# A change to a kernel

A Trainium2 kernel in raw Bass. Each change is traced through the code before it is run; then its result is given, and at the end why.

## The inputs

The reference program's inputs, by name, type and shape:

~~~text
x: float32 [4, 512, 512]
ctx_1024: float32 [4, 1601, 256]
pos_1xS: int32 [1, 512]
mask_BxS_ik0: int32 [4, 512]
L0_xattn_W_mem: float32 [512, 256]
L0_xattn_W_gate: float32 [512, 1024]
L0_xattn_b_gate: float32 [512]
L0_xattn_norm_w: float32 [512]
L1_xattn_ln_in_w: float32 [512]
L1_xattn_ln_post_attn_w: float32 [512]
L1_xattn_ln_post_cross_w: float32 [512]
L1_xattn_v_qkv: float32 [512, 1536]
L1_xattn_l_qkv: float32 [512, 1536]
L1_xattn_v_dense: float32 [512, 512]
L1_xattn_l_dense: float32 [512, 512]
L1_xattn_cq_w: float32 [512, 256]
L1_xattn_ckv_w: float32 [256, 512]
L1_xattn_cdense_w: float32 [256, 512]
L1_xattn_v_gate: float32 [512, 1376]
L1_xattn_v_up: float32 [512, 1376]
L1_xattn_v_down: float32 [1376, 512]
L1_xattn_l_gate: float32 [512, 1376]
L1_xattn_l_up: float32 [512, 1376]
L1_xattn_l_down: float32 [1376, 512]
~~~

## The kernel

This version passes the check below. Parts that the changes do not touch are left out, as marked.

~~~python
import concourse.bass as bass
from concourse import mybir
from contextlib import ExitStack
B, S, D = 4, 512, 512
KEYS, E = 1601, 256
P = 128
DT, ET, ST = D // P, E // P, S // P
KT = -(-KEYS // P)
KEY_TILES = [(i * P, min(P, KEYS - i * P)) for i in range(KT)]
KEY_BANKS = [(i * S, min(S, KEYS - i * S)) for i in range(-(-KEYS // S))]
KPAD = KEYS + KEYS % 2
NH, HD, CHD = 16, 32, 16
# ... lines 13 to 18 left out
def program(nc, t, out):
# ... lines 20 to 24 left out
    ones_d = scratch("ones_rows", [NH // 2, KPAD])
    k_heads_d = scratch("cross_k_by_part", [B, 2, ET * P, KPAD])
    q_heads_d = scratch("cross_q_by_part", [B, 2, ET * P, S])
    sums_d, shift_d = scratch("sums_by_head", [2, 4, S]), scratch("shift_by_head", [2, 4 * ST, P])
    inverse_d = scratch("inverse_sums", [2, P, NH // 4 * ST])
    v_heads_d = scratch("cross_v_by_group", [B, NH // 4, P, KT, 4, CHD + 1])
    w12_d = scratch("w_mem_gate", [E, D])
    h_d = scratch("stream_after_attention", [B, P, DT, S])
    qs_d, ks_d = scratch("self_q_by_part", [B, 2, D, S]), scratch("self_k_by_part", [B, 2, D, S])
    vs_d = scratch("self_v_by_group", [B, NH // 4, P, ST, P])
    att_d = scratch("self_rows_by_batch", [B, P, NH // 4, S])
    gated_d = scratch("stream_after_gate", [B, P, DT, S])
    early_d = scratch("early_v_by_batch", [B, 1, 1], i32)
    keep_d = scratch("keep_expert_by_token", [2, B, S])
    with ExitStack() as keep:
# ... lines 40 to 63 left out
        def stage(names):
            ctx = ExitStack()
            sems = [ctx.enter_context(nc.semaphore(n)) for n in names.split()]
            return ctx, sems
        ctx, sems = stage("s_one s_const s_st s_pos s_hot s_tab s_w s_ms s_wm s_w12 s_w12c")
        s_one, s_const, s_st, s_pos, s_hot, s_tab, s_w, s_ms, s_wm, s_w12, s_w12c = sems
        with ctx:
# ... lines 71 to 79 left out
            with nc.Block() as block:
                @block.sync
                def _(sp):
# ... lines 83 to 89 left out
                    sp.wait_ge(s_one, 1)
                    sp.dma_start(ones_d, ones_big[:, :]).then_inc(s_st, 16)
# ... lines 92 to 103 left out
                def _(dve):
# ... lines 105 to 108 left out
                    nc.vector.memset(ones_big[:, :], 1.0).then_inc(s_one, 1)
# ... lines 110 to 112 left out
                    nc.vector.tensor_scalar(wrap[:, :], posf[:, :], 0.0, float(S), ALU.is_lt, ALU.mult).then_inc(s_hot, 1)
# ... lines 114 to 120 left out
                    nc.vector.tensor_scalar(neg_ident[:, :], ident[:, :], -1.0, None, ALU.mult)
# ... lines 122 to 128 left out
                    nc.vector.tensor_tensor(out=w_both[:, :], in0=cols[:, 0, :], in1=cols[:, 1, :], op=ALU.mult)
# ... lines 130 to 155 left out
        def split_w(dve, n, s_loaded, s_high, s_split, s_used, rows=P, width=512):
            raw, hi, lo = (x[0:rows, n % k, 0:width] for x, k in ((w_raw, RAW), (w_hi, SPLIT), (w_lo, SPLIT)))
            dve.wait_ge(s_loaded[n % RAW], 16 * (n // RAW + 1))
            if n >= SPLIT:
                dve.wait_ge(s_used, n - SPLIT + 1)
# ... lines 161 to 175 left out
        def memory_attention(b, early, cn, xh, xl, early_v):
            NB = len(KEY_BANKS)
            NU = DT + ET * NB
# ... lines 179 to 187 left out
            with ctx:
# ... lines 189 to 194 left out
                shift = sb("shift", [P, ST, P], f32r, ctx=ctx)
# ... lines 196 to 204 left out
                with nc.Block() as block:
# ... lines 206 to 248 left out
                    def _(dve):
# ... lines 250 to 261 left out
                        for q in range(ST):
# ... lines 263 to 267 left out
                            nc.vector.tensor_scalar(shift[:, q, :], neg_ident[:, :], row_max[:, q:q + 1], None,
                                                    ALU.mult).then_inc(s["s_dg"], 1)
# ... lines 270 to 273 left out
                        nc.vector.tensor_tensor(out=keep_expert[:, 1, 0:S - 1], in0=one[:, 0:S - 1], in1=one[:, 1:S],
                                                op=ALU.mult).then_inc(s["s_k"], 1)
                        dve.wait_ge(s["s_k"], 3)
                        nc.vector.tensor_scalar(keep_expert[:, 0, :], keep_expert[:, 1, :], -1.0, 1.0, ALU.mult, ALU.add)
# ... lines 278 to 284 left out
                        nc.vector.reciprocal(rq[:, :], ps[:, 7, 0:ST]).then_inc(s["s_cn"], 1)
# ... lines 286 to 289 left out
                        for e in range(ET):
                            nc.vector.tensor_tensor(out=tmp[:, e, :], in0=unscaled[:, e, :], in1=ps[:, 6, :], op=ALU.mult)\
# ... lines 292 to 302 left out
                    def _(pe):
# ... lines 304 to 326 left out
                        def scores(kt):
# ... lines 328 to 331 left out
                            nc.tensor.matmul(bank, ones_r[:, 0:kn], shift[:, :, :].rearrange("p a n -> p (a n)"),
# ... lines 333 to 371 left out
        class Norm:
# ... lines 373 to 404 left out
            def apply(self, dve):
                s, rs, outs, full = self.s, self.rs, self.outs, self.full
                dve.wait_ge(s["s_ex"], 1)
                if self.NS == 2:
                    nc.vector.tensor_tensor(out=self.sums2[:, :], in0=rs[0], in1=rs[0], op=ALU.mult).then_inc(s["s_rs"], 1)
                    dve.wait_ge(s["s_ss"], 2)
                    dve.wait_ge(s["s_rs"], 1)
                    nc.vector.tensor_tensor(out=self.sums2[:, :], in0=self.sums2[:, :], in1=ps[:, self.bank + 1, :],
                                            op=ALU.mult).then_inc(s["s_rs"], 1)
                    for k in range(DT):
                        nc.vector.scalar_tensor_tensor(out=h[:, k, :], in0=h[:, k, :], scalar=cols[:, 0, k:k + 1],
                                                       in1=rs[0], op0=ALU.mult, op1=ALU.mult).then_inc(s["s_nh"], 1)
# ... lines 417 to 419 left out
                if len(outs) == 2:
                    for e in range(2):
                        nc.vector.tensor_tensor(out=self.kept[:, e, :], in0=rs[-1], in1=keep_expert[:, e, :],
                                                op=ALU.mult).then_inc(s["s_kp"], 1)
# ... lines 424 to 426 left out
                for n in range(len(tiles) + 1):
                    if n < len(tiles):
# ... lines 429 to 431 left out
                        nc.vector.scalar_tensor_tensor(out=full[:, n % 2, :], in0=h[:, k, :],
                                                       scalar=cols[:, self.w, k:k + 1], in1=by[e],
                                                       op0=ALU.mult, op1=ALU.mult).then_inc(s["s_n"], 1)
# ... lines 435 to 440 left out
        STACK = 3 * HD
        def gate_qkv(b, early, cn, early_v):
            names = ("s_c s_b s_eg s_g s_x s_xh s_xl s_sq s_sum s_ss s_rs s_tab s_h s_qf s_rot s_t1 s_rp s_rh s_rl s_rc s_rcc "
                     "s_vn s_up " + WSEMS)
# ... lines 445 to 453 left out
            with ctx:
# ... lines 455 to 465 left out
                with nc.Block() as block:
                    @block.sync
                    def _(sp):
                        for n in range(3 * G):
                            g, e, k = n // G, n % G // DT, n % DT
                            load_w(sp, n, weights[e][k * P:(k + 1) * P, g * D:(g + 1) * D], wl, s["s_ws"])
                            if n == RAW - 1:
                                sp.dma_start(keep_d[:, b, :].rearrange("e (a n) -> a e n", a=1), keep_expert[0:1, :, :])\
                                    .then_inc(s["s_up"], 16)
                                sp.dma_start(early_d[b], early_v[:, :]).then_inc(s["s_up"], 16)
                        sp.wait_ge(s["s_h"], DT)
                        sp.dma_start(gated_d[b], h[:, :, :]).then_inc(s["s_up"], 16)
                        for c in range(2 * DT):
                            dst, k = qs_d if c < DT else ks_d, c % DT
                            for part, rows, ready in ((0, hi, "s_rh"), (1, lo, "s_rl")):
                                sp.wait_ge(s[ready], c + 1)
                                sp.dma_start(dst[b, part, k * P:(k + 1) * P, :], rows[c].bitcast(f32)).then_inc(s["s_up"], 16)
                        sp.wait_ge(s["s_vn"], ST)
                        for g in range(NH // 4):
                            sp.dma_start(vs_d[b, g], v_nat[:, :, g * P:(g + 1) * P]).then_inc(s["s_up"], 16)
                        sp.wait_ge(s["s_up"], 16 * (3 + 4 * DT + NH // 4))
# ... lines 487 to 523 left out
                    def _(pool):
# ... lines 525 to 531 left out
                        for c in range(2 * DT):
# ... lines 533 to 537 left out
                            nc.gpsimd.tensor_tensor(out=t1[:, c % 2, :], in0=plain[:, c, :], in1=cos_r, op=ALU.mult)\
                                .then_inc(s["s_t1"], 1)
                    @block.vector
                    def _(dve):
# ... lines 542 to 548 left out
                        def fuse(j):
                            dve.wait_ge(s["s_eg"], j + 1)
                            dve.wait_ge(s["s_b"], j + 1)
                            nc.vector.tensor_tensor(out=eg[:, j, :], in0=eg[:, j, :], in1=ps[:, MC_BANKS[j], :], op=ALU.mult)\
# ... lines 553 to 556 left out
                        def mask_x(n):
# ... lines 558 to 562 left out
                            nc.vector.scalar_tensor_tensor(out=full[:, n % 2, :], in0=h[:, k, :], scalar=w_both[:, k:k + 1],
                                                           in1=keep_expert[:, e, :], op0=ALU.mult, op1=ALU.mult).then_inc(s["s_x"], 1)
# ... lines 565 to 569 left out
                        def second_sums():
                            dve.wait_ge(s["s_rs"], 2)
                            nc.vector.tensor_tensor(out=rs1[:, :], in0=rs0[:, :], in1=rs0[:, :], op=ALU.mult).then_inc(s["s_tab"], 1)
                            dve.wait_ge(s["s_ss"], 2)
                            dve.wait_ge(s["s_tab"], 1)
                            nc.vector.tensor_tensor(out=rs1[:, :], in0=rs1[:, :], in1=ps[:, bank[1], :], op=ALU.mult)\
                                .then_inc(s["s_tab"], 1)
                        def tables():
                            dve.wait_ge(s["s_rs"], 4)
                            nc.vector.tensor_tensor(out=rs1[:, :], in0=rs1[:, :], in1=rs0[:, :], op=ALU.mult).then_inc(s["s_tab"], 1)
                            dve.wait_ge(s["s_tab"], 3)
                            nc.vector.tensor_tensor(out=cos_r, in0=cos_t[:, :], in1=rs1[:, :], op=ALU.mult).then_inc(s["s_tab"], 1)
                            nc.vector.tensor_tensor(out=sin_r, in0=sin_t[:, :], in1=rs1[:, :], op=ALU.mult).then_inc(s["s_tab"], 1)
# ... lines 583 to 607 left out
                        for k in range(DT):
                            nc.vector.scalar_tensor_tensor(out=h[:, k, :], in0=h[:, k, :], scalar=cols[:, 0, k:k + 1],
                                                           in1=rs0[:, :], op0=ALU.mult, op1=ALU.mult).then_inc(s["s_h"], 1)
                        for n in range(2 * G, 2 * G + 2):
                            split(n)
                        for c in range(2 * DT + 1):
                            if c < 2 * DT:
# ... lines 615 to 617 left out
                                nc.vector.tensor_tensor(out=t2[:, c % 2, :], in0=ps[:, GATE_BANKS[c % 4], :], in1=sin_r,
                                                        op=ALU.mult).then_inc(s["s_rp"], 1)
# ... lines 620 to 700 left out
                                project(n, t0)
                        for_v_tokens(early_v, run)
                clear(sems)
        def self_side_work(groups, steps, maxima, lead):
            feed = [("max", 0, i) for i in range(maxima)] + [("turn", 0)]
            for g in range(1, groups):
                units = [("max", g, i) for i in range(maxima)]
                feed += units[:2] + [("turn", g - 1)] * (g > 1) + units[2:]
            feed.append(("turn", groups - 1))
            first = maxima + 1 + lead
            start, feed, given, by_step = feed[:first], feed[first:], 0, []
            for v in range(groups * steps):
                g, i = divmod(v, steps)
                now = [("flip", g - 1)] if g and i == 8 else []
                due = -(-(v + 1) * (maxima + 1) // steps)
                while feed and given < due:
# ... lines 717 to 728 stand in the diff
            GB, SCALE = NH // 4, float(HD) ** -0.5
            NG = B * GB
            max_units = [(0, 0, 4), (1, 0, 2), (1, 2, 2)] + [(q, j, 1) for q in (2, 3) for j in range(4)]
            score_units = [(kt, j, 1) for kt in (0, 1) for j in range(4)] + [(2, 0, 2), (2, 2, 2), (3, 0, 4)]
            NU = len(score_units)
            ends = {i: kt for i, (kt, j, n) in enumerate(score_units) if j + n == 4}
            start, by_step = self_side_work(NG, NU, len(max_units), 8)
            order = start + [o for now in by_step for o in now]
            banked = [o for o in order if o[0] in ("max", "turn")]
            place = {o: n for n, o in enumerate(banked)}
            VALUES, SUMS, SCORES = 3, 4, 5
            with ctx:
                k_r, q_r = sb("k_ring", [P, RING * 4, S], f32r, ctx=ctx), sb("q_ring", [P, RING * 4, S], f32r, ctx=ctx)
                v_r = sb("v_ring", [P, RING, ST, P], ctx=ctx)
                row_max = sb("row_max_s", [P, 2, 4, ST], ctx=ctx)
                shift = sb("shift_s", [4 * ST, 2, P], f32r, ctx=ctx)
                pT = sb("pT_s", [P, 3, 4, S], ctx=ctx)
                osb, att = sb("osb_s", [P, 2, 2, S], ctx=ctx), sb("att_s", [P, 2, S], ctx=ctx)
                sums, rq = sb("sums_s", [P, 4 * ST], ctx=ctx), sb("rq_s", [P, 4 * ST], ctx=ctx)
                rq_rows = sb("rq_rows_s", [P, S], ctx=ctx)
                def heads_of(bank, n, width):
                    return bank[:, 0:n * width].rearrange("p (j k) -> p j k", j=n)
# ... lines 751 to 759 stand in the diff
                            for ring, src, parts in ((q_r, qs_d, (0, 0, 1)), (k_r, ks_d, (0, 1, 0))):
# ... lines 761 to 778 stand in the diff
                            pool.wait_ge(s["s_ro"], 16 * (2 * g + 1))
                            if g:
                                pool.wait_ge(s["s_rq"], g)
                            pool.dma_start(sums[:, :], sums_d[g % 2].rearrange("j (c n) -> (j c) n", n=4 * ST)).then_inc(s["s_rs"], 16)
                        def scale_rows(g):
                            pool.wait_ge(s["s_rq"], g + 1)
                            pool.dma_start(inverse_d[g % 2], rq[:, :]).then_inc(s["s_ro"], 16)
                            pool.wait_ge(s["s_ro"], 16 * (2 * g + 2))
                            if g:
                                pool.wait_ge(s["s_at"], g)
                            for j in range(4):
                                pool.dma_start(rq_rows[j * HD:(j + 1) * HD, :],
                                               inverse_d[g % 2, j * HD:(j + 1) * HD, :].rearrange("(o c) n -> o (c n)", o=1)
# ... lines 792 to 813 stand in the diff
                            act.wait_ge(s["s_pv"], ST * (g + 1))
                            if g >= 2:
                                act.wait_ge(s["s_at"], g - 1)
                            nc.scalar.activation(osb[:, g % 2, :, :], ps[:, VALUES:SUMS + 1, :], ACT.Copy).then_inc(s["s_ob"], 1)
                        for v in range(NG * NU):
                            g, i = divmod(v, NU)
                            kt, j, n = score_units[i]
                            u, width = g * ST + kt, S - kt * P
                            act.wait_ge(s["s_sc"], v + 1)
                            if u >= 3 and j == 0:
                                act.wait_ge(s["s_pv"], u - 2)
                            nc.scalar.activation(pT[:, u % 3, j:j + n, 0:width], heads_of(ps[:, SCORES + v % 3, :], n, width),
                                                 ACT.Exp, scale=SCALE).then_inc(s["s_exp"], 1)
                            if g and i == 2:
                                keep_sums(g - 1)
                        keep_sums(NG - 1)
                    @block.vector
                    def _(dve):
                        for o in order:
                            g = o[1]
                            if o[0] == "flip":
                                dve.wait_ge(s["s_rs"], 16 * (g + 1))
                                if g:
                                    dve.wait_ge(s["s_ro"], 32 * g)
                                nc.vector.reciprocal(rq[:, :], sums[:, :]).then_inc(s["s_rq"], 1)
                            else:
                                n = place[o]
                                bank = ps[:, n % 3, :]
                                if o[0] == "turn" and g >= 2:
                                    dve.wait_ge(s["s_so"], 16 * (g - 1))
                                dve.wait_ge(s["s_fill"], n + 1)
                                if o[0] == "max":
                                    q, j, heads = max_units[o[2]]
                                    nc.vector.tensor_reduce(out=row_max[:, g % 2, j:j + heads, q],
                                                            in_=heads_of(bank, heads, (q + 1) * P), axis=AX.X, op=ALU.max)\
# ... lines 849 to 854 stand in the diff
                            if o not in place:
                                return
                            n, g = place[o], o[1]
                            bank = ps[:, n % 3, :]
                            if n >= 3:
                                pe.wait_ge(s["s_used"], n - 2)
                            if o[0] == "max":
                                q, j, heads = max_units[o[2]]
                                width, cut, at = (q + 1) * P, slice(q * P, (q + 1) * P), 4 * (g % RING) + j
                                if o[2] == 0:
                                    pe.wait_ge(s_kq[g % RING], 16 * KQ_LOADS * (g // RING + 1))
                                nc.tensor.matmul(heads_of(bank, heads, width)[:, :, cut], ident_b[:, :], mask_qk[:, 0:heads, :],
                                                 start=True, stop=False, skip_group_check=True)
                                for m in range(heads):
                                    last = nc.tensor.matmul(bank[:, m * width:(m + 1) * width], q_r[0:STACK, at + m, cut],
                                                            k_r[0:STACK, at + m, 0:width], start=False, stop=m == heads - 1,
                                                            skip_group_check=True)
                            else:
                                pe.wait_ge(s["s_used"], place["max", g, len(max_units) - 1] + 1)
# ... lines 874 to 877 left out
                        def scores(v):
# ... lines 879 to 882 left out
                            if v == 0:
                                pe.wait_ge(s["s_one"], 16)
                            if i == 0:
                                pe.wait_ge(s["s_sh"], 16 * (g + 1))
# ... lines 887 to 890 left out
                            for m in range(heads):
                                last = nc.tensor.matmul(bank[:, m * width:(m + 1) * width], k_r[0:STACK + 1, at + m, cut],
                                                        q_r[0:STACK + 1, at + m, kt * P:S], start=False, stop=m == heads - 1,
                                                        skip_group_check=True)
                            last.then_inc(s["s_sc"], 1)
                        def values(v):
# ... lines 897 to 902 left out
                            if kt == 0:
                                pe.wait_ge(s_vr[g % RING], 16 * (g // RING + 1))
                                if g:
                                    pe.wait_ge(s["s_ob"], g)
                            for m in range(4):
                                nc.tensor.matmul(ps[m * HD:(m + 1) * HD, VALUES, kt * P:S],
                                                 v_r[:, g % RING, kt, m * HD:(m + 1) * HD], pT[:, u % 3, m, 0:width],
# ... lines 910 to 918 left out
                        for v in range(NG * NU):
                            todo = [o for o in by_step[v] if o in place]
# ... lines 921 to 930 left out
        def add_projection(b, tiles, early_v):
# ... lines 932 to 936 left out
            with ctx:
                att, own = sb("att_in", [P, DT, S], ctx=ctx), sb("own", [P, 2, 2, S], ctx=ctx)
                ah, al = (sb(f"att_{n}", [P, 2, DT, S], f32r, ctx=ctx) for n in ("h", "l"))
                with nc.Block() as block:
                    @block.sync
                    def _(sp):
                        for k in range(DT):
                            sp.dma_start(att[:, k, :], att_d[b, :, k, :]).then_inc(s["s_att"], 16)
# ... lines 945 to 968 left out
                    def _(dve):
                        def mask_rows(n):
# ... lines 971 to 975 left out
                            nc.vector.tensor_tensor(out=own[:, k % 2, e, :], in0=att[:, k, :], in1=keep_expert[:, e, :],
                                                    op=ALU.mult).then_inc(s["s_own"], 1)
# ... lines 978 to 1001 left out
        def cross_projections(b):
            names = "s_c s_th s_tl s_k s_h s_l s_v s_vc s_q s_qh s_ql s_up s_ms " + NORM_SEMS + WSEMS
# ... lines 1004 to 1006 left out
            NB, RING = len(KEY_BANKS), 7
# ... lines 1008 to 1011 left out
            with ctx:
# ... lines 1013 to 1019 left out
                with nc.Block() as block:
                    @block.sync
                    def _(sp):
# ... lines 1023 to 1028 left out
                        sp.dma_start(h_d[b], h[:, :, :]).then_inc(s["s_up"], 16)
                        sp.wait_ge(s["s_vc"], KT)
                        for g in range(NH // 4):
                            sp.dma_start(v_heads_d[b, g], v_aug[:, :, 4 * g:4 * g + 4, :]).then_inc(s["s_up"], 16)
                        for o, i in made[KT:]:
                            if o == "k":
                                c, (k0, kn) = i // NB, KEY_BANKS[i % NB]
                                kn += kn % 2
                                for part, src, ready in ((0, hi, "s_h"), (1, lo, "s_l")):
                                    sp.wait_ge(s[ready], i + 1)
                                    sp.dma_start(k_heads_d[b, part, c * P:(c + 1) * P, k0:k0 + kn],
                                                 src[:, c, k0:k0 + kn].bitcast(f32)).then_inc(s["s_up"], 16)
                            else:
                                for part, src, ready in ((0, q_hi, "s_qh"), (1, q_lo, "s_ql")):
                                    sp.wait_ge(s[ready], i + 1)
                                    sp.dma_start(q_heads_d[b, part, i * P:(i + 1) * P, :], src[:, i, :].bitcast(f32))\
                                        .then_inc(s["s_up"], 16)
                        sp.wait_ge(s["s_up"], 16 * (1 + NH // 4 + 2 * ET * NB + 2 * ET))
# ... lines 1047 to 1139 left out
        def cross_side_work(groups, steps, maxima, lead):
            feed = [("max", 0, i) for i in range(maxima)] + [("turn", 0)]
            for g in range(1, groups):
                units = [("max", g, i) for i in range(maxima)]
                feed += units[:2] + [("turn", g - 1)] * (g > 1) + units[2:]
            feed.append(("turn", groups - 1))
            first = maxima + 1 + lead
            start, feed, given, by_step = feed[:first], feed[first:], 0, []
            for u in range(groups * steps):
                g, kt = divmod(u, steps)
                now = []
                if g and kt == 7:
                    now.append(("flip", g - 1))
                due = -(-(u + 1) * (maxima + 1) // steps)
                while feed and given < due:
                    now.append(feed.pop(0))
                    given += 1
                by_step.append(now)
            early = [("dense", b, j) for b in range(groups // 4 - 1) for j in range(4)]
            by_step.append([("flip", groups - 1)] + early + [("dense", groups // 4 - 1, j) for j in range(4)])
            return start, by_step
        def cross_attention(h_all):
            RING, KQ_LOADS = 3, 12
            names = ("s_zero s_kq0 s_kq1 s_kq2 s_v0 s_v1 s_v2 s_one s_cw s_ch s_cl s_hin s_fill s_used s_rm s_sh s_sc s_exp "
                     "s_pv s_ob s_rs s_rq s_so s_ro s_rb s_at s_ac s_high s_low")
            ctx, sems = stage(names)
            s = dict(zip(names.split(), sems))
            s_kq, s_vr = ([s[f"{n}{i}"] for i in range(RING)] for n in ("s_kq", "s_v"))
            GB, SCALE = NH // 4, float(CHD) ** -0.5
            NG = B * GB
            PAIRS, QUARTERS = 2, len(MAX_STARTS)
            UNITS = PAIRS * ST * QUARTERS
            start, by_step = cross_side_work(NG, KT, UNITS, 12)
            order = start + [o for now in by_step for o in now]
            banked = [o for o in order if o[0] in ("max", "turn", "dense")]
            place = {o: n for n, o in enumerate(banked)}
            with ctx:
                k_r = sb("kx_ring", [P, RING, 2, KPAD], f32r, ctx=ctx)
                q_r = sb("qx_ring", [P, RING, 2, S], f32r, ctx=ctx)
                v_r = sb("vx_ring", [P, RING, KT, 4, CHD + 1], ctx=ctx)
# ... lines 1180 to 1182 left out
                shift = sb("shift_x", [4 * ST, 2, P], ctx=ctx, dt=f32r)
                pT = sb("pT_x", [P, 3, 4, S], ctx=ctx)
                osb, att = sb("osb_x", [P, 2, S], ctx=ctx), sb("att_x", [P, S], ctx=ctx)
                sums, rq = sb("sums_x", [P, 4 * ST], ctx=ctx), sb("rq_x", [P, 4 * ST], ctx=ctx)
                rq_rows = sb("rq_rows", [P, S], ctx=ctx)
                pairs = sb("att_pairs", [P, 2, S], ctx=ctx)
                ah, al = sb("cross_h", [P, NG // 2, S], f32r, ctx=ctx), sb("cross_l", [P, NG // 2, S], f32r, ctx=ctx)
                with nc.Block() as block:
                    @block.sync
                    def _(sp):
                        def load_keys(g):
                            b, i, r0 = g // GB, g % RING, g % GB * 4 * CHD
                            if g >= RING:
                                sp.wait_ge(s["s_sc"], 4 * KT * (g - RING + 1))
                            else:
                                sp.wait_ge(s["s_zero"], 2 * (g + 1))
                            for ring, src in ((q_r, q_heads_d), (k_r, k_heads_d)):
                                for par in range(2):
                                    for r in range(3):
                                        rows = slice(par * STEP + r * CHD, par * STEP + (r + 1) * CHD)
                                        part = src[b, (r // 2 if ring is q_r else r % 2), r0:r0 + 4 * CHD, :]
                                        heads = part.rearrange("(a two r) n -> two r a n", two=2, r=CHD)
                                        sp.dma_start(ring[rows, i, :, :].bitcast(f32), heads[par]).then_inc(s_kq[i], 16)
                        def load_values(g):
                            if g >= RING:
                                sp.wait_ge(s["s_pv"], KT * (g - RING + 1))
                            sp.dma_start(v_r[:, g % RING, :, :, :], v_heads_d[g // GB, g % GB]).then_inc(s_vr[g % RING], 16)
                        load_keys(0)
                        load_keys(1)
                        load_values(0)
                        sp.dma_start(cd[:, 0:ET, :], t["L1_xattn_cdense_w"].rearrange("(a p) n -> p a n", p=P)).then_inc(s["s_cw"], 16)
                        load_values(1)
                        sp.wait_ge(s["s_zero"], 2 * RING)
                        for par in range(2):
                            row = par * STEP + SHIFT
                            sp.dma_start(k_r[row:row + 1, :, :, :].bitcast(f32).rearrange("o i a n -> o (i a) n"),
                                         ones_d[0:2 * RING].rearrange("(o h) n -> o h n", o=1)).then_inc(s["s_one"], 16)
                        for g in range(2, NG):
                            load_keys(g)
                            load_values(g)
                            sp.dma_start(h_all[:, (g - 2) // DT, (g - 2) % DT, :], h_d[(g - 2) // DT, :, (g - 2) % DT, :])\
                                .then_inc(s["s_hin"], 16)
                        for k in range(NG - 2, B * DT):
                            sp.dma_start(h_all[:, k // DT, k % DT, :], h_d[k // DT, :, k % DT, :]).then_inc(s["s_hin"], 16)
                        sp.wait_ge(s["s_hin"], 16 * B * DT)
                    @block.gpsimd
                    def _(pool):
                        def shifts(g):
                            pool.wait_ge(s["s_used"], place["turn", g] + 1)
                            pool.dma_start(shift_d[g % 2], shift[:, g % 2, :].bitcast(f32)).then_inc(s["s_so"], 16)
                            pool.wait_ge(s["s_so"], 16 * (g + 1))
                            heads = shift_d[g % 2].rearrange("(a two q) n -> two a (q n)", two=2, q=ST)
                            pool.dma_start(q_r[SHIFT:P:STEP, g % RING, :, :].bitcast(f32), heads).then_inc(s["s_sh"], 16)
                        def scale_rows(g):
                            pool.wait_ge(s["s_ob"], g + 1)
                            if g:
                                pool.wait_ge(s["s_rq"], g)
                            pool.dma_start(sums_d[g % 2], osb[CHD:P:HD, g % 2, :]).then_inc(s["s_ro"], 16)
                            pool.wait_ge(s["s_ro"], 16 * (2 * g + 1))
                            pool.dma_start(sums[:, :], sums_d[g % 2].rearrange("j (c n) -> (j c) n", n=4 * ST)).then_inc(s["s_rs"], 16)
                            pool.wait_ge(s["s_rq"], g + 1)
                            pool.dma_start(inverse_d[g % 2], rq[:, :]).then_inc(s["s_ro"], 16)
                            pool.wait_ge(s["s_ro"], 16 * (2 * g + 2))
                            if g:
                                pool.wait_ge(s["s_at"], g)
                            for j in range(4):
                                pool.dma_start(rq_rows[j * HD:(j + 1) * HD, :],
                                               inverse_d[g % 2, j * HD:(j + 1) * HD, :].rearrange("(o c) n -> o (c n)", o=1)
                                               .broadcast_to((HD, S))).then_inc(s["s_rb"], 16)
                        def pack(g):
                            pool.wait_ge(s["s_rb"], 64 * (g + 1))
                            if g:
                                pool.wait_ge(s["s_ac"], 64 * g)
                            nc.gpsimd.tensor_tensor(out=att[:, :], in0=osb[:, g % 2, :], in1=rq_rows[:, :], op=ALU.mult)\
                                .then_inc(s["s_at"], 1)
                            pool.wait_ge(s["s_at"], g + 1)
                            if g >= 4 and g % 2 == 0:
                                pool.wait_ge(s["s_low"], g // 2 - 1)
                            for j in range(4):
                                row = g % 2 * 4 * CHD + j * CHD
                                pool.dma_start(pairs[row:row + CHD, g // 2 % 2, :], att[j * HD:j * HD + CHD, :])\
# ... lines 1264 to 1268 left out
                        shifts(0)
                        for g in range(NG):
                            if g:
                                scale_rows(g - 1)
                            if g + 1 < NG:
                                shifts(g + 1)
# ... lines 1275 to 1278 left out
                        scale_rows(NG - 1)
# ... lines 1280 to 1282 left out
                    def _(act):
                        def keep_sums(g):
                            act.wait_ge(s["s_pv"], KT * (g + 1))
                            if g >= 2:
                                act.wait_ge(s["s_at"], g - 1)
                            nc.scalar.activation(osb[:, g % 2, :], ps[:, 4, :], ACT.Copy).then_inc(s["s_ob"], 1)
# ... lines 1289 to 1311 left out
                    def _(dve):
                        for i in range(RING):
                            nc.vector.memset(q_r[:, i, :, :].bitcast(f32), 0.0).then_inc(s["s_zero"], 1)
                            nc.vector.memset(k_r[:, i, :, :].bitcast(f32), 0.0).then_inc(s["s_zero"], 1)
                        for o in order:
# ... lines 1317 to 1322 left out
                            if o[0] == "flip":
# ... lines 1324 to 1327 left out
                                nc.vector.reciprocal(rq[:, :], sums[:, :]).then_inc(s["s_rq"], 1)
                            else:
                                n, g = place[o], o[1]
                                at = 2 * (n % 2)
                                if o[0] == "turn" and g >= 2:
                                    dve.wait_ge(s["s_so"], 16 * (g - 1))
                                dve.wait_ge(s["s_fill"], n + 1)
                                if o[0] == "max":
                                    pair, quarter, q = o[2] % PAIRS, o[2] // PAIRS % QUARTERS, o[2] // (PAIRS * QUARTERS)
                                    nc.vector.tensor_reduce(out=quarters[:, g % 2, pair, :, q, quarter],
                                                            in_=ps[:, at:at + 2, 0:MAXW], axis=AX.X, op=ALU.max)\
                                        .then_inc(s["s_used"], 1)
                                elif o[0] == "turn":
                                    nc.vector.tensor_copy(shift[:, g % 2, :], ps[0:4 * ST, at, 0:P]).then_inc(s["s_used"], 1)
                                else:
                                    b, j = o[1], o[2]
                                    dve.wait_ge(s["s_hin"], 16 * B * DT)
                                    nc.vector.tensor_tensor(out=h_all[:, b, j, :], in0=h_all[:, b, j, :], in1=ps[:, at, :],
                                                            op=ALU.add).then_inc(s["s_used"], 1)
                                if o[0] == "max" and o[2] == UNITS - 1:
                                    dve.wait_ge(s["s_used"], n + 1)
# ... lines 1349 to 1353 left out
                    def _(pe):
                        def fill(o):
                            if o not in place:
                                return
                            n, g = place[o], o[1]
                            at = 2 * (n % 2)
                            if n >= 2:
                                pe.wait_ge(s["s_used"], n - 1)
                            if o[0] == "max":
# ... lines 1363 to 1366 left out
                                for par in range(2):
                                    rows = slice(par * STEP, par * STEP + SHIFT)
                                    last = nc.tensor.matmul(ps[:, at + par, 0:MAXW], q_r[rows, g % RING, pair, q * P:(q + 1) * P],
                                                            k_r[rows, g % RING, pair, k0:k0 + MAXW], start=True, stop=True)
                            elif o[0] == "turn":
# ... lines 1372 to 1383 left out
                        def scores(u, pair):
                            g, kt = divmod(u, KT)
                            k0, kn = KEY_TILES[kt]
                            if kt == 0 and pair == 0:
                                pe.wait_ge(s["s_one"], 32)
                                pe.wait_ge(s["s_sh"], 16 * (g + 1))
# ... lines 1390 to 1392 left out
                            for par in range(2):
                                rows = slice(par * STEP, par * STEP + SHIFT + 1)
                                nc.tensor.matmul(ps[0:kn, 5 + (v + par) % 3, :], k_r[rows, g % RING, pair, k0:k0 + kn],
                                                 q_r[rows, g % RING, pair, :], start=True, stop=True).then_inc(s["s_sc"], 1)
                        def values(u, part):
                            g, kt = divmod(u, KT)
                            kn = KEY_TILES[kt][1]
                            if part == 0:
                                pe.wait_ge(s["s_exp"], 4 * u + 4)
                                if kt == 0:
                                    pe.wait_ge(s_vr[g % RING], 16 * (g // RING + 1))
                                if kt == 0 and g:
                                    pe.wait_ge(s["s_ob"], g)
                            queries = slice(part * S // 2, (part + 1) * S // 2)
                            for j in range(4):
                                last = nc.tensor.matmul(ps[j * HD:j * HD + CHD + 1, 4, queries], v_r[0:kn, g % RING, kt, j, :],
# ... lines 1409 to 1416 left out
                        for u in range(NG * KT):
                            todo = [o for o in by_step[u] if o in place]
# ... lines 1419 to 1432 left out
                        for o in by_step[NG * KT]:
                            fill(o)
                clear(sems)
        def feed_forward(expert, groups, h_all, x_hi, x_lo, keep_all, flags=None):
# ... lines 1437 to 1441 left out
            NC, NG = len(HID_TILES), len(groups)
# ... lines 1443 to 1446 left out
            for c in range(ALL):
                tiles.append(("d", c))
                if c + 2 < ALL:
                    tiles += [("g", c + 2), ("u", c + 2)]
            place = {o: n for n, o in enumerate(tiles)}
            def rows(i):
                return slice(groups[i] * P, (groups[i] + 1) * P)
            def by_batch(tile):
                return tile.rearrange("p (b n) -> p b n", n=P)
            with ctx:
# ... lines 1457 to 1461 left out
                with nc.Block() as block:
                    @block.sync
                    def _(sp):
# ... lines 1465 to 1468 left out
                        for n, (w, c) in enumerate(tiles):
# ... lines 1470 to 1475 left out
                            if n == RAW - 1 and normed:
                                for e in range(2):
                                    sp.dma_start(keep_all[:, e, :, :], keep_d[e:e + 1].broadcast_to((P, B, S)))\
# ... lines 1479 to 1484 left out
                    def _(act):
# ... lines 1486 to 1493 left out
                        def round_x(i, k):
                            act.wait_ge(s["s_nx"], DT * i + k + 1)
                            nc.scalar.activation(x_hi[:, groups[i], k, :], full[:, k % 2, :], ACT.Copy).then_inc(s["s_nhi"], 1)
# ... lines 1497 to 1502 left out
                        for c in range(ALL):
                            i, cn = c // NC, HID_TILES[c % NC][1]
                            act.wait_ge(s["s_wu"], place["g", c] + 1)
# ... lines 1506 to 1509 left out
                            if c >= 2:
                                act.wait_ge(s["s_wu"], place["d", c - 2] + 1)
# ... lines 1512 to 1521 left out
                    def _(pool):
                        for c in range(ALL):
# ... lines 1524 to 1527 left out
                            nc.gpsimd.tensor_tensor(out=by_batch(sg[0:cn, c % 2, :]), in0=by_batch(sg[0:cn, c % 2, :]),
                                                    in1=keep_all[0:cn, expert, :, rows(i)], op=ALU.mult).then_inc(s["s_kp"], 1)
# ... lines 1530 to 1537 left out
                    def _(dve):
                        def split_tile(w, c):
                            cn = HID_TILES[c % NC][1]
                            rows_, width = (cn, D) if w == "d" else (P, DT * cn)
                            split_w(dve, place[w, c], wl, s["s_wh"], s["s_ws"], s["s_wu"], rows_, width)
# ... lines 1543 to 1545 left out
                        def scale_x(i, k):
# ... lines 1547 to 1550 left out
                            nc.vector.scalar_tensor_tensor(out=by_batch(full[:, k % 2, :]), in0=h_all[:, :, k, rows(i)],
                                                           scalar=cols[:, 3, k:k + 1], in1=by_batch(rs[:, :]),
                                                           op0=ALU.mult, op1=ALU.mult).then_inc(s["s_nx"], 1)
                        def rest_x(i, k):
                            dve.wait_ge(s["s_nhi"], DT * i + k + 1)
                            nc.vector.tensor_tensor(out=x_lo[:, groups[i], k, :], in0=full[:, k % 2, :],
                                                    in1=x_hi[:, groups[i], k, :].bitcast(f32), op=ALU.subtract)\
# ... lines 1558 to 1576 left out
                        for c in range(ALL):
# ... lines 1578 to 1582 left out
                            dve.wait_ge(s["s_wu"], place["u", c] + 1)
                            nc.vector.tensor_tensor(out=prod[0:cn, c % 2, :], in0=ps[0:cn, 6 + c % 2, :], in1=sg[0:cn, c % 2, :],
                                                    op=ALU.mult).then_inc(s["s_mu"], 1)
# ... lines 1586 to 1589 left out
                            if c % NC == 0 and c or c == ALL - 1:
                                last = c // NC - 1 if c < ALL - 1 else NG - 1
                                dve.wait_ge(s["s_wu"], place["d", NC * last + NC - 1] + 1)
# ... lines 1593 to 1603 left out
                    def _(pe):
# ... lines 1605 to 1609 left out
                        for n, (w, c) in enumerate(tiles):
# ... lines 1611 to 1629 left out
                            else:
# ... lines 1631 to 1637 left out
                                for k in range(DT):
                                    cut = slice(k * cn, (k + 1) * cn)
                                    last = three(bank, w_hi[:, slot, cut], w_lo[:, slot, cut], x_hi[:, groups[i], k, :],
# ... lines 1641 to 1712 left out
~~~

## The check

Each version is built for the chip and then run in the instruction-level simulator with its race detector on. The run must end, and the outputs must be finite and agree with the reference within bounds. A version can fail by a data race, a semaphore race, a deadlock, NaN or inf, wrong values, a read of memory that it has not written, or a refusal by the build. The simulator fills memory that was never written with NaN and refuses most reads of bytes that still belong to an earlier tile. The race detector takes semaphore waits and drains, with what follows from them, as order. Queue order serves between TensorE's matmuls and transposes, except in the row-tile case below; on another engine it does not order a compute instruction's write after an earlier compute instruction's read, whatever the distance. It also counts as data races, when nothing orders them, two engines on one PSUM bank and 32-partition quadrant, reads included; two matmuls from different row tiles of one tiling mode into one bank and quadrant; and two Pool instructions in which different Q7 cores both read or both write the same 16 partitions, the cores being counted from each operand's start partition. A wait on an engine's compute instruction covers its earlier compute instructions. Most reads of SBUF or PSUM bytes last written under another tensor's name are refused, padding included.

## Change 1, to the kernel above

~~~diff
--- before.py
+++ after.py
@@ -717,12 +717,12 @@
                     now.append(feed.pop(0))
                     given += 1
                 by_step.append(now)
-            by_step.append([("flip", groups - 1)])
+            by_step.append([])
             return start, by_step
         def self_attention():
             RING, KQ_LOADS = 4, 6
             names = ("s_kq0 s_kq1 s_kq2 s_kq3 s_v0 s_v1 s_v2 s_v3 s_one s_fill s_used s_so s_sh s_sc s_exp s_pv s_ob s_ro s_rs "
-                     "s_rq s_rb s_at s_up")
+                     "s_rq s_rb s_at s_up0 s_up1 s_last s_end")
             ctx, sems = stage(names)
             s = dict(zip(names.split(), sems))
             s_kq, s_vr = ([s[f"{n}{i}"] for i in range(RING)] for n in ("s_kq", "s_v"))
@@ -751,9 +751,7 @@
                 with nc.Block() as block:
                     @block.sync
                     def _(sp):
-                        sp.dma_start(k_r[STACK:STACK + 1, :, :].bitcast(f32).rearrange("a (r h) n -> a r (h n)", r=8),
-                                     ones_d[:, 0:RING * 4 // 8 * S].rearrange("(a r) n -> a r n", a=1)).then_inc(s["s_one"], 16)
-                        for g in range(NG):
+                        def load_keys(g):
                             b, i, rows = g // GB, g % RING, slice(g % GB * P, (g % GB + 1) * P)
                             if g >= RING:
                                 sp.wait_ge(s["s_sc"], NU * (g - RING + 1))
@@ -761,18 +759,36 @@
                                 for r, part in enumerate(parts):
                                     sp.dma_start(ring[r * HD:(r + 1) * HD, 4 * i:4 * i + 4, :].bitcast(f32),
                                                  src[b, part, rows, :].rearrange("(j d) n -> d j n", d=HD)).then_inc(s_kq[i], 16)
+                        def load_values(g):
                             if g >= RING:
                                 sp.wait_ge(s["s_pv"], ST * (g - RING + 1))
-                            sp.dma_start(v_r[:, i, :, :], vs_d[b, g % GB]).then_inc(s_vr[i], 16)
+                            sp.dma_start(v_r[:, g % RING, :, :], vs_d[g // GB, g % GB]).then_inc(s_vr[g % RING], 16)
+                        def shifts(g):
+                            sp.wait_ge(s["s_used"], place["turn", g] + 1)
+                            sp.dma_start(shift_d[g % 2], shift[:, g % 2, :].bitcast(f32)).then_inc(s["s_so"], 16)
+                            sp.wait_ge(s["s_so"], 16 * (g + 1))
+                            i = g % RING
+                            sp.dma_start(q_r[STACK:STACK + 1, 4 * i:4 * i + 4, :].bitcast(f32),
+                                         shift_d[g % 2].rearrange("(o j q) n -> o j (q n)", o=1, q=ST)).then_inc(s["s_sh"], 16)
+                        load_keys(0)
+                        load_keys(1)
+                        sp.dma_start(k_r[STACK:STACK + 1, :, :].bitcast(f32).rearrange("a (r h) n -> a r (h n)", r=8),
+                                     ones_d[:, 0:RING * 4 // 8 * S].rearrange("(a r) n -> a r n", a=1)).then_inc(s["s_one"], 16)
+                        load_values(0)
+                        shifts(0)
+                        load_values(1)
+                        load_keys(2)
+                        load_values(2)
+                        for g in range(1, NG):
+                            if g + 2 < NG:
+                                load_keys(g + 2)
+                                load_values(g + 2)
+                            shifts(g)
+                        sp.wait_ge(s["s_last"], 2)
+                        sp.dma_start(att_d[B - 1, :, GB - 1, :], att[:, (NG - 1) % 2, :]).then_inc(s["s_end"], 16)
+                        sp.wait_ge(s["s_end"], 16)
                     @block.gpsimd
                     def _(pool):
-                        def shifts(g):
-                            pool.wait_ge(s["s_used"], place["turn", g] + 1)
-                            pool.dma_start(shift_d[g % 2], shift[:, g % 2, :].bitcast(f32)).then_inc(s["s_so"], 16)
-                            pool.wait_ge(s["s_so"], 16 * (g + 1))
-                            i = g % RING
-                            pool.dma_start(q_r[STACK:STACK + 1, 4 * i:4 * i + 4, :].bitcast(f32),
-                                           shift_d[g % 2].rearrange("(o j q) n -> o j (q n)", o=1, q=ST)).then_inc(s["s_sh"], 16)
                         def spread_sums(g):
                             pool.wait_ge(s["s_ob"], g + 1)
                             pool.dma_start(sums_d[g % 2], osb[0:P:HD, g % 2, 1, :]).then_inc(s["s_ro"], 16)
@@ -792,22 +808,16 @@
                                                .broadcast_to((HD, S))).then_inc(s["s_rb"], 16)
                             pool.wait_ge(s["s_rb"], 64 * (g + 1))
                             if g >= 2:
-                                pool.wait_ge(s["s_up"], 16 * (g - 1))
+                                pool.wait_ge(s[f"s_up{g % 2}"], 16 * (g // 2))
                             nc.gpsimd.tensor_tensor(out=att[:, g % 2, :], in0=osb[:, g % 2, 0, :], in1=rq_rows[:, :], op=ALU.mult)\
                                 .then_inc(s["s_at"], 1)
                             pool.wait_ge(s["s_at"], g + 1)
-                            pool.dma_start(att_d[g // GB, :, g % GB, :], att[:, g % 2, :]).then_inc(s["s_up"], 16)
-                        shifts(0)
-                        for g in range(NG):
-                            if g:
-                                spread_sums(g - 1)
-                            if g + 1 < NG:
-                                shifts(g + 1)
-                            if g:
-                                scale_rows(g - 1)
-                        spread_sums(NG - 1)
-                        scale_rows(NG - 1)
-                        pool.wait_ge(s["s_up"], 16 * NG)
+                            pool.dma_start(att_d[g // GB, :, g % GB, :], att[:, g % 2, :]).then_inc(s[f"s_up{g % 2}"], 16)
+                        for g in range(NG - 1):
+                            spread_sums(g)
+                            scale_rows(g)
+                        for i in range(2):
+                            pool.wait_ge(s[f"s_up{i}"], 16 * (NG // 2 - i))
                     @block.scalar
                     def _(act):
                         def keep_sums(g):
@@ -849,6 +859,14 @@
                                         .then_inc(s["s_used"], 1)
                                 else:
                                     nc.vector.tensor_copy(shift[:, g % 2, :], bank[0:4 * ST, 0:P]).then_inc(s["s_used"], 1)
+                        g = NG - 1
+                        dve.wait_ge(s["s_ob"], NG)
+                        dve.wait_ge(s["s_at"], g)
+                        nc.vector.reciprocal(rq_rows[:, :], osb[:, g % 2, 1, :]).then_inc(s["s_last"], 1)
+                        dve.wait_ge(s["s_last"], 1)
+                        dve.wait_ge(s[f"s_up{g % 2}"], 16 * (g // 2))
+                        nc.vector.tensor_tensor(out=att[:, g % 2, :], in0=osb[:, g % 2, 0, :], in1=rq_rows[:, :], op=ALU.mult)\
+                            .then_inc(s["s_last"], 1)
                     @block.tensor
                     def _(pe):
                         def fill(o):
~~~

### Trace

1. Hunks in order.
 - `self_side_work`: the closing `[("flip", groups - 1)]` becomes `[]`.
 - Names: `s_up` goes; `s_up0 s_up1 s_last s_end` come.
 - sync: loads split into `load_keys` and `load_values`; `shifts` moves here from gpsimd; the ones load moves later; a tail stores the last `att` to `att_d`.
 - gpsimd: `shifts` gone; loop is `range(NG - 1)` of `spread_sums`, `scale_rows`; att stores alternate two semaphores.
 - vector: tail for g = 15 writes `rq_rows` by reciprocal of `osb`, then `att`, counted by `s_last`.

2. Numbers. NG = 16, `score_units` = 4+4+2+1 = 11, `max_units` = 1+2+8 = 11, RING = 4. The start list takes 11+1+8 = 20 items: all max of group 0, turn 0, max 0..7 of group 1. Each group of steps up to group 13 then issues 12 items of the feed. Group 0: max1 8..10, max2 0,1, turn1, max2 2..7. In general, during group g: the rest of max(g+1), turn(g+1) sixth, most of max(g+2).

3. Does sync deadlock at the start? PE needs keys 0 (`s_kq[0]` >= 96) and keys 1 for the start list, and both are issued before anything that waits. `shifts(0)` waits `s_used` >= place 11 + 1 = 12, reached from group 0 alone. `scores` at v = 0 needs `s_one` 16 and `s_sh` 16: both issued by then. Values 0 were issued before `shifts(0)`. Keys 2, wanted in group 0's steps, follow `shifts(0)` with no wait on them.

4. Middle trip, g = 2. `load_keys(4)` waits `s_sc` >= 11, `load_values(4)` waits `s_pv` >= 4, then `shifts(2)`. PE needs `shifts(2)` only at the first score of group 2. All scores of group 0 are a whole group earlier. Values of group 0 must finish within group 1's steps. Their exact lag is in left-out lines, but `keep_sums(0)`, placed on ACT after exp unit (1,2), waits `s_pv` >= 4, and score banks turn over every 3 units, so those values cannot lie behind group 2. Trip g = 13: `load_keys(15)` waits 11*12 = 132, group 11's scores; g = 14 and 15 only run `shifts`. No cycle. max(g+2) in group g's steps finds its keys, since `load_keys(g + 2)` precedes `shifts(g)`.

5. Slot reuse. Keys g+2 overwrite the slot of g-2. Readers are the score matmuls of g-2, covered by `NU * (g - RING + 1)`, and its earlier maxima on the same PE queue. Values overwrite under `s_pv`. Per-slot semaphores refill only after PE took the previous full count, so no intermediate mixing of increments.

6. `shifts` on another queue: is row 96 of `q_r` free? Slot g%4 was last read by scores of g-4. `s_used` for turn g follows a DVE copy that waited `s_fill` from PE's turn g, queued later than those scores. Key loads touch rows 0:96 and shifts row 96, disjoint. The `shift_d[g % 2]` rewrite: its old reader is the `s_sh` DMA of g-2, which PE waited on at the first score of g-2, before turn g. The write-then-read inside `shifts` has `sp.wait_ge(s["s_so"], 16 * (g + 1))`. The Trainium skill's DMA page demands such a wait since queues do not order DMAs; it is there. `s_sh` in flight twice? Turn g+1 is mid group g, after PE met `s_sh` 16(g+1). Not twice.

7. Pool order without shifts. `spread_sums(g)` waits `s_ob` g+1, given after exp (g+1, 2); flip g sits at step 8 of group g+1. For g = 14: ob 15 at (15,2), flip 14 at (15,8). So the 15 flips 0..14 match 15 pool trips; flip 15 is absent and nobody waits `s_rq` 16. `sums` rewrite waits `s_rq` g; `rq` rewrite waits `s_ro` 32g; the `inverse_d` reader is covered by `s_rb` 64(g+1). These remain.

8. Split `s_up`. g = 2: `s_up0` >= 16, store 0. g = 3: `s_up1` >= 16, store 1. g = 14: `s_up0` >= 112, stores 0,2..12, seven. Final: `16 * (NG // 2 - i)` = 128 for even (0..14, eight) and 112 for odd (1..13, seven). Exact.

9. ACT: `keep_sums(15)` waits `s_pv` 64 and `s_at` >= 14; pool gives 15. That 14 also means att 13 and its completed spread, so `osb` slot 1 is free.

10. DVE tail. `s_ob` 16 gives `osb[:, 1]` written. `s_at` 15: the pool multiply of g = 14 has read `rq_rows`, and it had waited all `s_rb` DMAs, so overwriting `rq_rows` is ordered after reads and writes. Reciprocal to multiply: `dve.wait_ge(s["s_last"], 1)` closes the same-engine read after write. The `att` slot 1 write: `s_up1` >= 16*7 = 112, store 13 complete. Operands are fp32 SBUF from partition 0, [128, 512], legal for this engine. DVE blocking here holds nobody up: all `s_used` and flips precede it.

11. Is `osb[:, 1, 1, :]` a proper sum on all 128 partitions? The old route took rows `0:P:HD` and broadcast each to 32 rows. The new one reads each row itself. The sums matmul lies in left-out lines. ACT copies the whole `ps[:, VALUES:SUMS + 1, :]`, 128 partitions, which fits a 32-column ones stationary per head giving equal rows; a one-column one would leave the others unwritten or stale. This cannot be closed from print, but the printed lines show no contrary sign.

12. The last store: `att_d[B - 1, :, GB - 1, :]` is group 15 = (3, 3), from slot 1. `s_last` 2 gates it; `s_end` 16 is waited before the block ends. Pool's stores hit other slices. Stage semaphores go from 22 to 25. The change adds no buffer. The emptied list keeps `by_step` length 177.

13. Weighing. No cycle, unordered pair or miscount appears. The riskiest new access is the DVE overwrite of `rq_rows` and `att` slot 1, closed by `dve.wait_ge(s["s_at"], g)` and the `s_up1` wait at 112. The residual doubt is the row content of the SUMS bank, which would yield wrong values or NaN. The forecast is that it passes.

Verdict before the run: it passes the check (chance of passing: 88 in 100).

### Result

The version passed the check. It also gave the right result on a Trainium2 chip.

## Why change 1 passed

A near version failed with a semaphore race:

~~~text
SemaphoreRace: SP (I-2292) increments semaphore 188:s_up from 240 to 256 and is not ordered after Pool (I-5386)'s wait for it >= 240, which can be met by Pool (I-2561) (incremented it to 240) and also by this update: on hardware the wait may pass after either.
~~~

From that version to this one:

~~~diff
--- before.py
+++ after.py
@@ -723,5 +723,5 @@
             RING, KQ_LOADS = 4, 6
             names = ("s_kq0 s_kq1 s_kq2 s_kq3 s_v0 s_v1 s_v2 s_v3 s_one s_fill s_used s_so s_sh s_sc s_exp s_pv s_ob s_ro s_rs "
-                     "s_rq s_rb s_at s_up s_last")
+                     "s_rq s_rb s_at s_up0 s_up1 s_last s_end")
             ctx, sems = stage(names)
             s = dict(zip(names.split(), sems))
@@ -786,6 +786,6 @@
                             shifts(g)
                         sp.wait_ge(s["s_last"], 2)
-                        sp.dma_start(att_d[B - 1, :, GB - 1, :], att[:, (NG - 1) % 2, :]).then_inc(s["s_up"], 16)
-                        sp.wait_ge(s["s_up"], 16 * NG)
+                        sp.dma_start(att_d[B - 1, :, GB - 1, :], att[:, (NG - 1) % 2, :]).then_inc(s["s_end"], 16)
+                        sp.wait_ge(s["s_end"], 16)
                     @block.gpsimd
                     def _(pool):
@@ -809,12 +809,14 @@
                             pool.wait_ge(s["s_rb"], 64 * (g + 1))
                             if g >= 2:
-                                pool.wait_ge(s["s_up"], 16 * (g - 1))
+                                pool.wait_ge(s[f"s_up{g % 2}"], 16 * (g // 2))
                             nc.gpsimd.tensor_tensor(out=att[:, g % 2, :], in0=osb[:, g % 2, 0, :], in1=rq_rows[:, :], op=ALU.mult)\
                                 .then_inc(s["s_at"], 1)
                             pool.wait_ge(s["s_at"], g + 1)
-                            pool.dma_start(att_d[g // GB, :, g % GB, :], att[:, g % 2, :]).then_inc(s["s_up"], 16)
+                            pool.dma_start(att_d[g // GB, :, g % GB, :], att[:, g % 2, :]).then_inc(s[f"s_up{g % 2}"], 16)
                         for g in range(NG - 1):
                             spread_sums(g)
                             scale_rows(g)
+                        for i in range(2):
+                            pool.wait_ge(s[f"s_up{i}"], 16 * (NG // 2 - i))
                     @block.scalar
                     def _(act):
@@ -863,5 +865,5 @@
                         nc.vector.reciprocal(rq_rows[:, :], osb[:, g % 2, 1, :]).then_inc(s["s_last"], 1)
                         dve.wait_ge(s["s_last"], 1)
-                        dve.wait_ge(s["s_up"], 16 * (g - 1))
+                        dve.wait_ge(s[f"s_up{g % 2}"], 16 * (g // 2))
                         nc.vector.tensor_tensor(out=att[:, g % 2, :], in0=osb[:, g % 2, 0, :], in1=rq_rows[:, :], op=ALU.mult)\
                             .then_inc(s["s_last"], 1)
~~~

The delicate place is the completion count of the `att` stores, now issued from two engines. Pool stores groups 0 to 14 and SP stores group 15.

In the near version all of them raised `s_up`. SP issues after `s_last` 2. Behind that stand `s_at` >= 15 and `dve.wait_ge(s["s_up"], 16 * (g - 1))`, which is 224, or 14 stores. Nothing there orders SP's store after completion of Pool's fifteenth, or after Pool's wait for 240. Either may therefore meet a Pool wait for 240, and the message names exactly this: SP (I-2292) against Pool (I-2561). That wait, I-5386, stands in no printed line of the near version. It is likely a closing wait on Pool's own 15 stores.

The rule comes from the message: a wait must not be satisfiable by different unordered increments. The DMA page of the Trainium skill agrees that DMAs in flight on one semaphore can fill each other's count.

Here SP raises only `s_end` and waits for 16. Pool's even stores raise `s_up0` to 128, its odd ones `s_up1` to 112, and Pool waits for both totals. The DVE wait of 112 on `s_up1` needs all seven odd stores, store 13 included, and no other store can supply that count.

The trace in hindsight. The forecast was right. Step 8 recounts the split semaphores correctly (112 and 128 at the ends) and step 12 notes `s_end`, but neither asks whether SP's store could meet a wait meant for Pool's. Step 13 puts the main risk at `rq_rows` and `att` slot 1 instead. Step 12 is false in "Stage semaphores go from 22 to 25". The old list holds 23 names and the new one 26. Step 11 left open, on left-out lines, whether every row of the SUMS bank holds its head's sum; the pass in the simulator and the right result on the chip settle that for the check's inputs. Step 4 partly rested on the unprinted lag of the value matmuls; no deadlock occurred.

To carry over. When one store of a series moves to another engine's queue, check for every wait on the shared completion semaphore whether the moved store's increment could meet it before the store it stands for; a semaphore of its own closes that.
